# A change to a kernel

A Trainium2 kernel in raw Bass. Each change is traced through the code before it is run; then its result is given, and at the end why.

## The inputs

The reference program's inputs, by name, type and shape:

~~~text
L0_attn_hidden_states: float32 [4, 512, 512]
L0_attn_attention_mask: int32 [2, 1024]
L0_attn_ln_g: float32 [512]
L0_attn_ln_b: float32 [512]
L0_attn_Wq: float32 [512, 512]
L0_attn_bq: float32 [512]
L0_attn_Wqa: float32 [512, 512]
L0_attn_bqa: float32 [512]
L0_attn_Wk: float32 [512, 512]
L0_attn_bk: float32 [512]
L0_attn_Wka: float32 [512, 512]
L0_attn_bka: float32 [512]
L0_attn_Wv: float32 [512, 512]
L0_attn_bv: float32 [512]
L0_ffn_gate_w: int32 [2048, 512]
L0_ffn_gate_scale: float32 [2048]
L0_ffn_up_w: int32 [2048, 512]
L0_ffn_up_scale: float32 [2048]
L0_ffn_down_w: int32 [512, 2048]
L0_ffn_down_scale: float32 [512]
L1_attn_Wq: float32 [512, 2048]
L1_attn_Wk: float32 [512, 2048]
L1_attn_Wv: float32 [512, 2048]
L1_attn_Wz: float32 [512, 2048]
L1_attn_Wa: float32 [512, 16]
L1_attn_Wb: float32 [512, 16]
L1_attn_conv_q_w: float32 [2048, 4]
L1_attn_conv_k_w: float32 [2048, 4]
L1_attn_conv_v_w: float32 [2048, 4]
L1_attn_norm_w: float32 [2048]
L1_attn_Wout: float32 [2048, 512]
L1_ffn_Wg: float32 [8, 512, 512]
L1_ffn_Wu: float32 [8, 512, 512]
L1_ffn_Wd: float32 [8, 512, 512]
L1_ffn_Wr: float32 [512, 8]
L1_ffn_temperature: float32 [1]
~~~

## The kernel

This version passes the check below. Parts that the changes do not touch are left out, as marked.

~~~python
import math
from contextlib import ExitStack, contextmanager
import numpy as np
import concourse.bass as bass
from concourse import mybir
F32 = mybir.dt.float32
F32R = mybir.dt.float32r
I32 = mybir.dt.int32
ALU = mybir.AluOpType
ACT = mybir.ActivationFunctionType
AX = mybir.AxisListType
P = 128
BATCH, SEQ, HID = 4, 512, 512
TOK = BATCH * SEQ
KC = HID // P
NTT = TOK // P
TPB = SEQ // P
HEADS, HDIM, LAGS = 16, 128, 4
INNER = 2048
EXPERTS, EXPERT_WIDTH = 8, 512
UNIT = 256
FPU = UNIT // P
LN_EPS = 1e-5
# ... lines 24 to 27 left out
def product(pe, out, left, right, first=True, last=True):
# ... lines 29 to 35 left out
class Sems:
    def __init__(self, nc, prefix):
        self.nc, self.prefix = nc, prefix
# ... lines 39 to 48 left out
class Chain:
    def __init__(self, eng, sem):
        self.eng, self.sem, self.n = eng, sem, 0
# ... lines 52 to 55 left out
def until(eng, sem, value):
    if not isinstance(value, int) or value > 0:
        eng.wait_ge(sem, value)
class Pooled:
    NAMES = ("q", "k", "qa", "v", "ka")
    SUM, FIRST, SECOND, GAINED, TOTAL = range(5)
    def __init__(self, nc, mem, places, banks, norms):
        sem = Sems(nc, "pool")
        self.mem, (self.first, self.norm) = mem, norms
        self.x_tok, self.ident, self.half = mem["x_tok"], mem["ident"], mem["minus_half"][:, 0:TPB]
        by_chunk = lambda what: places[what].rearrange("p (k n) -> p k n", n=SEQ)
        self.w_hi, self.w_lo = ({n: by_chunk(f"w_{n}_{part}") for n in self.NAMES} for part in ("hi", "lo"))
# ... lines 68 to 74 left out
        self.col, self.scaled, self.ones = places["col"], places["scaled"], places["ones"]
        self.banks, self.pair, self.other = banks
# ... lines 77 to 91 left out
        self.s_t, self.s_hf, self.s_hhi, self.s_hlo = sem("t"), sem("hf"), sem("hhi"), sem("hlo")
# ... lines 93 to 100 left out
    def step(self, kind, b, m, n):
        return b * len(self.order[kind]) + self.order[kind][n, m]
# ... lines 103 to 114 left out
    def row(self, b, t):
        return self.x_tok[:, (b * TPB + t) * HID:(b * TPB + t + 1) * HID]
# ... lines 117 to 172 left out
    def feature(self, act, b, k):
        act.wait_ge(self.s_t, b * KC + k + 1)
        bank = (self.pair + self.other)[k] if b == 0 else self.pair[k % 2]
        act.activation(self.hf(k), bank.rearrange("p (t n) -> p t n", n=P), ACT.Identity, bias=self.column(1, k),
                       scale=self.column(0, k)).then_inc(self.s_hf, 1)
# ... lines 178 to 205 left out
    def exponential(self, act, kind, b, m):
# ... lines 207 to 212 left out
        act.activation(self.expw[:, m, :], self.banks[m], ACT.Exp, bias=self.scaled[:, n:n + 1],
                       scale=1.0 / math.sqrt(HID)).then_inc(self.s_ev, 1)
    def inverses(self, act, kind, b, ms):
# ... lines 216 to 222 left out
        for m in ms:
            act.wait_ge(self.s_inv[kind], self.inverted(b, m, 0) + 1)
            act.activation(self.inverse(kind, b, m), self.inverse(kind, b, m), ACT.Exp,
                           scale=-1.0).then_inc(self.s_inv[kind], 1)
# ... lines 227 to 287 left out
    def totals(self, dve, kind, b, ms):
        every = self.ones.to_broadcast([P, SEQ])
        for m in ms:
            c = self.out[kind][:, m, :]
            self.own(dve, kind, b, m, self.GAINED)
            dve.tensor_tensor_scan(c, every, c, 0.0, ALU.mult, ALU.subtract).then_inc(self.s_step[kind], 1)
    def add_back(self, dve, b, t, banks):
        dve.wait_ge(self.s_b, b * TPB + t + 1)
        dve.tensor_tensor(self.row(b, t), self.row(b, t), banks[t], ALU.add).then_inc(self.s_add, 1)
# ... lines 297 to 300 left out
class Turn:
    def __init__(self, nc, name, mem):
        sem = Sems(nc, name)
        self.mem = mem
        self.s_turn, self.s_hi, self.s_lo = sem("turn"), sem("hi"), sem("lo")
        self.banks = {}
    def turn(self, pe, g, banks, s_row=None, free=None, tiles=range(TPB)):
        self.banks[g] = banks
        for t in tiles:
            if s_row is not None:
                pe.wait_ge(s_row, g * TPB + t + 1)
# ... lines 312 to 322 left out
    def high(self, act, g, tiles=range(TPB)):
        for t in tiles:
            act.wait_ge(self.s_turn, g * TPB + t + 1)
            act.activation(self.place("xT_hi", g, t), self.turned(g, t), ACT.Copy).then_inc(self.s_hi, 1)
    def low(self, dve, g, tiles=range(TPB)):
        for t in tiles:
            dve.wait_ge(self.s_hi, g * TPB + t + 1)
            dve.tensor_tensor(self.place("xT_lo", g, t), self.turned(g, t), f32(self.place("xT_hi", g, t)),
                              ALU.subtract).then_inc(self.s_lo, 1)
class Norm:
    def __init__(self, nc, ctx, name, mem):
        sem = Sems(nc, name)
        self.mem = mem
        small = lambda what, shape: ctx.enter_context(nc.sbuf_tensor(f"{name}_{what}", shape, F32))
        self.stats, self.mv = small("stats", [P, TPB, 6]), small("mv", [P, TPB, 2])
        self.std, self.rstd = small("std", [P, TPB]), small("rstd", [P, TPB])
        self.s_stat, self.s_std, self.s_row = sem("stat"), sem("std"), sem("row")
    def of(self, g, n):
        return g * (2 * TPB + 1) + n
    def row(self, g, t):
        return self.mem["x_tok"][:, (g * TPB + t) * HID:(g * TPB + t + 1) * HID]
    def statistics(self, dve, g):
        for t in range(TPB):
            self.statistic(dve, g, t)
        self.aggregate(dve, g)
    def statistic(self, dve, g, t):
        dve.bn_stats(self.stats[:, t, :], self.row(g, t)).then_inc(self.s_stat, 1)
    def aggregate(self, dve, g):
        for t in range(TPB):
            dve.wait_ge(self.s_stat, self.of(g, t + 1))
            dve.bn_aggr(self.mv[:, t, :], self.stats[:, t, :]).then_inc(self.s_stat, 1)
        dve.wait_ge(self.s_stat, self.of(g, 2 * TPB))
        dve.tensor_scalar(self.std[:, :], self.mv[:, :, 1], LN_EPS, None, ALU.add).then_inc(self.s_stat, 1)
    def root(self, pool, g):
        pool.wait_ge(self.s_stat, self.of(g, 2 * TPB + 1))
        pool.tensor_tensor(self.rstd[:, :], self.std[:, :], self.mem["minus_half"][:, 0:TPB],
                           ALU.pow).then_inc(self.s_std, 1)
    def normalise(self, dve, g):
        dve.wait_ge(self.s_std, g + 1)
        for t in range(TPB):
# ... lines 363 to 379 stand in the diff
            dve.bn_aggr(self.mv[:, t, :], self.stats[:, t, :]).then_inc(self.s_stat, 1)
        dve.wait_ge(self.s_stat, self.of(g, 2 * TPB))
        dve.tensor_scalar(self.cols(self.std, g), self.mv[:, :, 1], LN_EPS, None, ALU.add).then_inc(self.s_stat, 1)
        dve.tensor_scalar(self.cols(self.mean, g), self.mv[:, :, 0], -1.0, None, ALU.mult).then_inc(self.s_stat, 1)
    def root(self, pool, g):
        pool.wait_ge(self.s_stat, self.of(g, 2 * TPB + 2))
        pool.tensor_tensor(self.cols(self.rstd, g), self.cols(self.std, g), self.mem["minus_half"][:, 0:TPB],
                           ALU.pow).then_inc(self.s_std, 1)
        pool.wait_ge(self.s_std, 2 * g + 1)
        pool.tensor_tensor(self.cols(self.bias, g), self.cols(self.mean, g), self.cols(self.rstd, g),
                           ALU.mult).then_inc(self.s_std, 1)
# ... lines 391 to 399 stand in the diff
        sem = Sems(nc, name)
        self.x_tok, self.xT_hi, self.xT_lo = mem["x_tok"], mem["xT_hi"], mem["xT_lo"]
        self.quantised, self.expert_weight = scales is not None, expert_weight
        if scales is not None:
            self.scale_gate, self.scale_up, self.scale_down = scales
        self.flat, self.w_hi, self.w_lo = places["raw"], places["w_hi"], places["w_lo"]
        self.gated, self.inner = places["gated"], places["inner"]
        self.in_hi, self.in_lo = places["in_hi"], places["in_lo"]
        self.G, self.U, self.D = banks
        self.s_raw = [sem("raw0"), sem("raw1")]
        self.s_deq, self.s_whi, self.s_wlo = sem("deq"), sem("whi"), sem("wlo")
        self.s_g, self.s_u, self.s_silu, self.s_h = sem("g"), sem("u"), sem("silu"), sem("h")
        self.s_hhi, self.s_hlo, self.s_d, self.s_acc = sem("hhi"), sem("hlo"), sem("d"), sem("acc")
# ... lines 413 to 416 left out
    def dequantise(self, dve, u):
        flat = self.flat[u % 2]
        dve.wait_ge(self.s_raw[u % 2], (u // 2 + 1) * 48)
        for m in range(2):
            dve.tensor_scalar(flat[m], flat[m].bitcast(I32), 128.0, None, ALU.subtract).then_inc(self.s_deq, 1)
# ... lines 422 to 426 left out
    def split_hi(self, act, u, mats=range(3)):
        for m in mats:
# ... lines 429 to 432 left out
            act.activation(self.w_hi[u % 2][m], self.flat[u % 2][m], ACT.Copy).then_inc(self.s_whi, 1)
    def split_lo(self, pool, u, mats=range(3)):
        for m in mats:
            pool.wait_ge(self.s_whi, u * 3 + m + 1)
            pool.tensor_tensor(self.w_lo[u % 2][m], self.flat[u % 2][m], f32(self.w_hi[u % 2][m]),
                               ALU.subtract).then_inc(self.s_wlo, 1)
    def gate_up(self, pe, u, t, halves=range(FPU)):
        p = u % 2
        if t == 0:
            pe.wait_ge(self.s_wlo, u * 3 + 2)
        for f in halves:
            r = u * self.CH + t * FPU + f
            until(pe, self.s_h, r - 1)
            for m, (out, done) in enumerate(((self.G, self.s_g), (self.U, self.s_u))):
                left = [(self.w_hi[p][m][:, k * UNIT + f * P:k * UNIT + (f + 1) * P],
                         self.w_lo[p][m][:, k * UNIT + f * P:k * UNIT + (f + 1) * P]) for k in range(KC)]
                right = [(self.xT_hi[t][:, k, :], self.xT_lo[t][:, k, :]) for k in range(KC)]
                product(pe, out[f], left, right).then_inc(done, 1)
    def down(self, pe, u, t, free=None, banks=None):
        p, s = u % 2, u * BATCH + t
        if t == 0:
            pe.wait_ge(self.s_wlo, u * 3 + 3)
        pe.wait_ge(self.s_hlo, (s + 1) * FPU)
        for tt in range(TPB):
            until(pe, self.s_acc, s * TPB + tt - (TPB - 1))
            if free is not None:
                free(tt)
            at = slice(tt * P, (tt + 1) * P)
            left = [(self.in_hi[t % 2][:, f, at], self.in_lo[t % 2][:, f, at]) for f in range(FPU)]
# ... lines 462 to 467 stand in the diff
        until(act, self.s_h, r - 1)
        if self.quantised:
            ins = act.activation(self.gated[f], self.G[f], ACT.Silu,
                                 scale=self.scale_gate[:, u * FPU + f:u * FPU + f + 1])
        else:
            ins = act.activation(self.gated[f], self.G[f], ACT.Silu)
        ins.then_inc(self.s_silu, 1)
    def inner_hi(self, act, u, t, f):
        act.wait_ge(self.s_h, u * self.CH + t * FPU + f + 1)
        until(act, self.s_d, (u * BATCH + t - 1) * TPB)
        act.activation(self.in_hi[t % 2][:, f, :], self.inner[f], ACT.Copy).then_inc(self.s_hhi, 1)
    def inner_lo(self, pool, u, t, f):
        pool.wait_ge(self.s_hhi, u * self.CH + t * FPU + f + 1)
        pool.tensor_tensor(self.in_lo[t % 2][:, f, :], self.inner[f], f32(self.in_hi[t % 2][:, f, :]),
                           ALU.subtract).then_inc(self.s_hlo, 1)
    def chunk(self, dve, u, t, f):
        r = u * self.CH + t * FPU + f
        dve.wait_ge(self.s_silu, r + 1)
        dve.wait_ge(self.s_u, r + 1)
        until(dve, self.s_hlo, r - 1)
        if self.quantised:
            ins = dve.scalar_tensor_tensor(self.inner[f], self.U[f], self.scale_up[:, u * FPU + f:u * FPU + f + 1],
                                           self.gated[f], op0=ALU.mult, op1=ALU.mult)
# ... lines 491 to 498 stand in the diff
            until(dve, self.s_acc, s - (TPB - 1))
            j = t * TPB + tt
            row = self.x_tok[:, j * HID:(j + 1) * HID]
            if self.expert_weight is None:
                ins = dve.tensor_tensor(row, out, row, ALU.add)
            else:
                e = j * EXPERTS + u * UNIT // EXPERT_WIDTH
                ins = dve.scalar_tensor_tensor(row, out, self.expert_weight[:, e:e + 1], row,
                                               op0=ALU.mult, op1=ALU.add)
            ins.then_inc(self.s_acc, 1)
    def added(self, eng, u, t):
        eng.wait_ge(self.s_acc, (u * BATCH + t + 1) * TPB)
class Projection:
    def __init__(self, nc, name, mem, w, n, by_token, n_tok, w_f, parts, rows, banks, scale=None, by_feature=None):
        sem = Sems(nc, name)
        self.mem, self.w, self.n, self.n_tok, self.scale = mem, w, n, n_tok, scale
        self.by_token, self.by_feature = by_token, by_feature
        self.w_f, (self.w_hi, self.w_lo), self.rows = w_f, parts, rows
        self.prod, self.turned = banks
        self.s_w, self.s_hi, self.s_lo = sem("w"), sem("hi"), sem("lo")
        self.s_p, self.s_r, self.s_t, self.s_c = sem("p"), sem("r"), sem("t"), sem("c")
        if by_feature is not None:
            self.s_out = sem("out")
    def load(self, sp):
        sp.dma_start(self.w_f, self.w).then_inc(self.s_w, 16)
    def split_hi(self, act):
        act.wait_ge(self.s_w, 16)
        act.activation(self.w_hi, self.w_f, ACT.Copy).then_inc(self.s_hi, 1)
    def split_lo(self, pool):
        pool.wait_ge(self.s_hi, 1)
        pool.tensor_tensor(self.w_lo, self.w_f, f32(self.w_hi), ALU.subtract).then_inc(self.s_lo, 1)
# ... lines 530 to 537 left out
    def row(self, act, b):
        act.wait_ge(self.s_p, b + 1)
        if b:
            act.wait_ge(self.s_t, b)
            if self.by_feature is not None:
                act.wait_ge(self.s_out, 16 * b)
        act.activation(self.rows, self.prod, ACT.Copy).then_inc(self.s_r, 1)
    def store(self, sp, b):
# ... lines 546 to 556 left out
    def take(self, dve, first, last):
# ... lines 558 to 561 left out
        else:
            dve.tensor_scalar(self.by_token[:, cols], self.turned[:, cols], self.scale, None,
                              ALU.mult).then_inc(self.s_c, 1)
class Route:
    CENTER, LOWER, UPPER = 1.0 / math.e, 0.5 - math.log(4.0 / 3.0), 0.5
    def __init__(self, nc, ctx, logits, temperature, number):
        sem = Sems(nc, "route")
        def small(what, shape):
            return ctx.enter_context(nc.sbuf_tensor(f"route_{what}", shape, F32))[:, :]
        self.num, self.temp, self.inv_t = small("num", [P, EXPERTS]), small("temp", [P, 1]), small("inv_t", [P, 1])
        self.s_in, self.s_own, self.s_t = sem("in"), sem("own"), sem("t")
        self.s_inh, self.s_dist, self.s_exp = sem("inh"), sem("dist"), sem("exp")
        self.out = logits.rearrange("p (j e) -> p j e", e=EXPERTS)
        self.temperature, self.number = temperature, number
    def place(self, views):
        tiles = [t.rearrange("p (j e) -> p j e", e=EXPERTS) for t in views[:9]]
        self.inh, self.dist, self.zone, self.wz, self.fb, self.key, self.picked, self.both, self.left = tiles
# ... lines 579 to 584 left out
        act.activation(self.inh, self.out, ACT.Sigmoid, scale=self.inv_t).then_inc(self.s_inh, 1)
# ... lines 586 to 588 left out
        act.activation(self.wz, self.dist, ACT.Exp, scale=-1.0 / 0.1).then_inc(self.s_exp, 1)
        act.activation(self.fb, self.dist, ACT.Exp, scale=-1.0 / 0.3).then_inc(self.s_exp, 1)
# ... lines 591 to 593 left out
    def vector(self, dve):
        inh, dist, zone, wz, fb, out = self.inh, self.dist, self.zone, self.wz, self.fb, self.out
        key, picked, both, left = self.key, self.picked, self.both, self.left
# ... lines 597 to 599 left out
        step = Chain(dve, self.s_own).link
# ... lines 601 to 603 left out
        step(dve.scalar_tensor_tensor(zone, inh, UPPER, zone, op0=ALU.is_le, op1=ALU.mult))
# ... lines 605 to 635 left out
class Step:
    def __init__(self, s):
        self.s, self.head, self.b = s, s // BATCH, s % BATCH
        self.wbuf, self.ybuf, self.rbuf = self.head % 2, s % 2, s % 4
def layers(nc, mem, a, lag_b, saved, store):
    x_tok, ident = mem["x_tok"], mem["ident"]
# ... lines 642 to 648 left out
    EUNITS = EXPERTS * EXPERT_WIDTH // UNIT
# ... lines 650 to 652 left out
    with phase(nc) as ctx:
        small = lambda what, n: ctx.enter_context(nc.sbuf_tensor(what, [P, n], F32))[:, :]
# ... lines 655 to 664 left out
        MAT = KC * HID
        small("spacing_of_rows", 336)
        early = overlay("pool", [(f"{what}_{part}", MAT, F32R) for what in ("w_qa", "w_v", "w_ka", "m")
                                 for part in ("hi", "lo")])
        for g in range(BATCH):
            for what in ("xT_hi", "xT_lo"):
                rows = ctx.enter_context(nc.sbuf_tensor(f"{what}{g}", [P, KC, SEQ], F32R))
                mem.setdefault(what, []).append(rows[:, :, :])
        xT_hi, xT_lo = mem["xT_hi"], mem["xT_lo"]
        scale_down = overlay("dense", [("scale_down", HID, F32)])["scale_down"]
# ... lines 675 to 684 stand in the diff
                          + [(what, MAT, F32) for what in ("xn", "kf", "mixed", "vf", "res", "qf")]
                          + [(what, MAT, F32R) for what in ("h_hi", "h_lo")]
                          + [("expw", MAT, F32), ("col", 7 * KC, F32), ("scaled", 2 * KC, F32), ("ones", 1, F32)]})
            norm_x = ScalarNorm(nc, room, "norm_x", mem)
        ffn = overlay("ffn", [(f"{what}{p}{m}", WIDTH, dt) for p in range(2)
                              for what, dt in (("raw", F32), ("w_hi", F32R), ("w_lo", F32R)) for m in range(3)]
                      + [(f"{what}{f}", SEQ, F32) for what in ("gated", "inner") for f in range(FPU)]
                      + [(f"{what}{r}", FPU * SEQ, F32R) for what in ("in_hi", "in_lo") for r in range(2)])
# ... lines 693 to 732 left out
        D = [T, O, OP0, OP1]
# ... lines 734 to 739 left out
        experts = Gated(nc, "experts", mem, places, gated_banks, expert_weight=expert_weight)
        factors = Projection(nc, "factors", mem, a["head_factors"], 2 * HEADS, lag_a, HEADS, w_f, factor_parts,
                             factor_rows, OP, scale=0.5, by_feature=lag_b)
# ... lines 743 to 751 left out
        s_silu, s_sz = sem("silu"), sem("sz")
# ... lines 753 to 763 left out
        s_y, s_yhi, s_ylo = sem("y"), sem("yhi"), sem("ylo")
        s_op, s_acc = sem("op"), sem("acc")
        s_mean, s_root = sem("mean"), sem("root")
        s_res, s_with = [sem("res0"), sem("res1")], sem("with")
        s_store = sem("store")
        def slots():
            for s in range(STEPS):
# ... lines 771 to 776 stand in the diff
            def _(sp):
                rows_of = lambda t, g: t[:, g * TPB * HID:(g + 1) * TPB * HID]
                def load_head(head):
                    for n in range(4):
                        sp.dma_start(raw[n], a["head_weights"][head, :, n * HW:(n + 1) * HW]).then_inc(s_raw, 16)
                    sp.dma_start(raw_out, a["head_out"][head, :, :]).then_inc(s_raw, 16)
                def factor_row(st):
                    row = st.head + HEADS
                    sp.dma_start(b_row[:, 0:SEQ], lag_b[row:row + 1, st.b * SEQ:(st.b + 1) * SEQ]
                                 .to_broadcast([P, SEQ])).then_inc(s_b, 16)
                def save(g):
                    sp.wait_ge(norm1.s_row, g * TPB + TPB)
                    if g > 1:
                        sp.wait_ge(s_save, g * 16)
                    sp.dma_start(rows_of(saved, g), rows_of(x_tok, g)).then_inc(s_save, 16)
                def load_residual(g):
                    for t in range(TPB):
                        j = g * TPB + t
                        sp.dma_start(residual[g % 2][t], saved[:, j * HID:(j + 1) * HID]).then_inc(s_res[g % 2], 16)
                pool_w = {n: a["w_" + n] for n in Pooled.NAMES}
                for t in range(TPB):
                    sp.dma_start(pooled.row(0, t), a["x"][0, t * P:(t + 1) * P, :]).then_inc(pooled.s_first[t], 16)
                pooled.load_weight(sp, pool_w, "q")
                sp.dma_start(ident[:, :], a["identity"]).then_inc(pooled.s_small, 16)
                sp.dma_start(pooled.col, a["columns"]).then_inc(pooled.s_small, 16)
# ... lines 802 to 866 left out
                sp.wait_ge(s_with, 2 * TPB)
                load_residual(3)
                sp.wait_ge(s_with, BATCH * TPB)
                sp.wait_ge(router.s_t, BATCH)
                sp.wait_ge(s_move2, STEPS * 32)
                experts.load(sp, 1, expert_w)
# ... lines 873 to 883 stand in the diff
                    left = [(head_hi[st.wbuf][n][:, k * HDIM:(k + 1) * HDIM], head_lo[st.wbuf][n][:, k * HDIM:(k + 1) * HDIM])
                            for k in range(KC)]
                    product(pe, out, left, [(xT_hi[st.b][:, k, :], xT_lo[st.b][:, k, :]) for k in range(KC)]).then_inc(done, 1)
                def out_projection(st, tiles):
                    if st.b == 0:
                        pe.wait_ge(s_wlo, st.head * 5 + 5)
                    pe.wait_ge(s_ylo, st.s + 1)
                    for t in tiles:
                        until(pe, s_acc, st.s * TPB + t - 1)
# ... lines 893 to 938 left out
                def early_turn(k):
# ... lines 940 to 942 left out
                    elif k == 2:
                        turn0.turn(pe, 0, [A, B, A, B], norm0.s_row, lambda t: pe.wait_ge(turn0.s_lo, t - 1), (2, 3))
# ... lines 945 to 948 left out
                turn0.turn(pe, 1, D, norm0.s_row, lambda t: pe.wait_ge(pooled.s_add, (BATCH - 2) * TPB + t + 1))
# ... lines 950 to 1057 left out
                pe.wait_ge(experts.s_h, FPU)
# ... lines 1059 to 1062 left out
                pe.wait_ge(s_acc, STEPS * TPB)
                router.product_row(pe, 0)
                pe.wait_ge(experts.s_h, 2 * FPU)
# ... lines 1066 to 1069 left out
                experts.gate_up(pe, 0, 2)
                router.turn_row(pe, 1)
                router.product_row(pe, 2)
                pe.wait_ge(experts.s_h, 3 * FPU)
                turn2.turn(pe, 3, [A, S0, S1, B], norm_2.s_row)
                router.turn_row(pe, 2)
                pe.wait_ge(turn2.s_lo, BATCH * TPB)
                router.product_row(pe, 3)
                router.turn_row(pe, 3)
                pe.wait_ge(s_osq, STEPS)
                experts.down(pe, 0, 0, free=lambda tt: pe.wait_ge(*(None, None, (router.s_r, BATCH), (router.s_c, 1))[tt])
# ... lines 1081 to 1094 stand in the diff
                    act.wait_ge(s_raw, head * 80 + 80)
                    for n in mats:
                        if n < 4:
                            act.activation(head_hi[buf][n], raw[n], ACT.Copy).then_inc(s_whi, 1)
                        else:
                            act.activation(wo_hi[buf], raw_out, ACT.Copy).then_inc(s_whi, 1)
                def weight(st, n, j):
                    return at(conv_t, st.head * (3 * LAGS) + n * LAGS + j)
                def step(layer, u, t):
                    for f in range(FPU):
                        layer.silu(act, u, t, f)
                        layer.inner_hi(act, u, t, f)
                def gates(st):
# ... lines 1108 to 1111 left out
                    for t in range(TPB):
                        tok = st.b * TPB + t
                        last = act.activation(gate[:, t, :], b_row[:, t * P:t * P + BAND], ACT.Tanh,
                                              scale=at(lag_a, st.head + tok * HEADS))
                    last.then_inc(s_gate, 1)
                def normed_values(st):
# ... lines 1118 to 1120 left out
                    for t in range(TPB):
                        last = act.activation(values[:, t * HDIM:(t + 1) * HDIM], T[:, t * P:(t + 1) * P], ACT.Copy,
                                              scale=at(rnorm[st.rbuf], 2 * t + 1))
# ... lines 1124 to 1132 left out
                def sum_squares(st):
                    act.wait_ge(s_ot, st.s + 1)
                    for t in range(TPB):
                        tok = st.b * TPB + t
                        last = act.activation(T[:, t * P:(t + 1) * P], T[:, t * P:(t + 1) * P], ACT.Square,
                                              scale=at(rnorm[st.rbuf], 2 * t), accum_out=at(ssum, st.head + tok * HEADS))
# ... lines 1139 to 1147 left out
                for n, c in ((0, 3), (1, 5)):
                    act.activation(pooled.scaled[:, n * KC:(n + 1) * KC], pooled.col[:, c * KC:(c + 1) * KC], ACT.Copy,
                                   scale=1.0 / math.sqrt(HID))
# ... lines 1151 to 1244 left out
                for f, l1, l2, l3 in slots():
# ... lines 1246 to 1268 left out
                    act.activation(c1, A, ACT.Copy, scale=weight(f, 0, TAPS)).then_inc(s_tap, 1)
# ... lines 1270 to 1276 left out
                    act.activation(c2, B, ACT.Copy, scale=weight(f, 1, TAPS)).then_inc(s_tap, 1)
# ... lines 1278 to 1291 left out
                    act.activation(cv, A, ACT.Copy, scale=weight(f, 2, TAPS)).then_inc(s_tap, 1)
# ... lines 1293 to 1317 left out
                for f in range(FPU):
                    experts.silu(act, 0, 2, f)
                router.row(act, 2)
                turn2.high(act, 3)
                router.row(act, 3)
                act.wait_ge(router.s_c, 1)
                route.scalar(act)
                for f in range(FPU):
                    experts.inner_hi(act, 0, 2, f)
                experts.silu(act, 0, 3, 0)
                act.wait_ge(s_op, STEPS * TPB)
                act.wait_ge(s_with, BATCH * TPB)
                experts.split_hi(act, 1, (0, 1))
                experts.silu(act, 0, 3, 1)
# ... lines 1332 to 1343 stand in the diff
                def split_head(head, buf, mats):
                    for n in mats:
                        pool.wait_ge(s_whi, head * 5 + (n + 1))
                        if n < 4:
                            pool.tensor_tensor(head_lo[buf][n], raw[n], f32(head_hi[buf][n]),
                                               ALU.subtract).then_inc(s_wlo, 1)
                        else:
                            pool.tensor_tensor(wo_lo[buf], raw_out, f32(wo_hi[buf]), ALU.subtract).then_inc(s_wlo, 1)
                def step(layer, u, t):
                    for f in range(FPU):
                        layer.inner_lo(pool, u, t, f)
                def mean_root(n, first, last):
                    pool.wait_ge(s_mean, 2 * n)
                    cols = slice(first * TPB, (last + 1) * TPB)
                    pool.tensor_tensor(ms[:, cols], ms[:, cols], half[:, cols], ALU.pow).then_inc(s_root, 1)
# ... lines 1359 to 1428 left out
                for f, l1, l2, l3 in slots():
# ... lines 1430 to 1435 left out
                    pool.tensor_tensor(r1, c1, cos, ALU.mult).then_inc(s_cos, 1)
                    pool.wait_ge(s_c2, f.s * TAPS + TAPS)
                    until(pool, s_move2, f.s * 32)
                    pool.tensor_tensor(r2, c2, cos, ALU.mult).then_inc(s_cos, 1)
# ... lines 1440 to 1442 left out
                    pool.tensor_tensor(squares[0], squares[0], squares[1], ALU.add).then_inc(s_pair, 1)
                    pool.wait_ge(s_n2, f.s + 1)
                    pool.tensor_tensor(rnorm[f.rbuf], norm2, half[:, 0:2 * TPB], ALU.pow).then_inc(s_rn, 1)
                mean_root(1, 0, 2)
                norm_2.root(pool, 0)
                norm_2.root(pool, 1)
                mean_root(2, 3, 3)
                router.split_lo(pool)
                experts.inner_lo(pool, 0, 0, 0)
                norm_2.root(pool, 2)
                experts.inner_lo(pool, 0, 0, 1)
                norm_2.root(pool, 3)
                step(experts, 0, 1)
# ... lines 1456 to 1469 stand in the diff
                    for f in range(FPU):
                        layer.chunk(dve, u, t, f)
                def normed(norm, g):
                    norm.statistics(dve, g)
                    norm.normalise(dve, g)
                def tap(n, st, src, out, shift, done):
                    until(dve, done, st.s * TAPS + shift - 1)
                    wj = at(conv_t, st.head * (3 * LAGS) + n * LAGS + TAPS - shift)
                    dve.scalar_tensor_tensor(out[:, shift:], src[:, 0:SEQ - shift], wj, out[:, shift:],
                                             op0=ALU.mult, op1=ALU.add).then_inc(done, 1)
                def accumulate(st, t):
                    row = x_tok[:, (st.b * TPB + t) * HID:(st.b * TPB + t + 1) * HID]
                    dve.wait_ge(s_op, st.s * TPB + t + 1)
                    if st.head == 0:
                        dve.wait_ge(s_save, max(st.b + 1, 2) * 16)
                        dve.tensor_scalar(row, OP[t % 2], at(rnorm[st.rbuf], 2 * t), None, ALU.mult).then_inc(s_acc, 1)
                    else:
                        until(dve, s_acc, st.s * TPB + t - 1)
                        dve.scalar_tensor_tensor(row, OP[t % 2], at(rnorm[st.rbuf], 2 * t), row,
                                                 op0=ALU.mult, op1=ALU.add).then_inc(s_acc, 1)
                def gains(st):
                    dve.wait_ge(s_gate, st.s + 1)
                    dve.scalar_tensor_tensor(gate[:, :, :], gate[:, :, :], 1.0,
                                             band_t.unsqueeze(1).to_broadcast([P, TPB, BAND]),
                                             op0=ALU.add, op1=ALU.mult).then_inc(s_gain, 1)
                def probabilities(st):
# ... lines 1496 to 1498 left out
                    dve.tensor_tensor(prob[:, :, :], gate[:, :, :], scores[:, :, 0:BAND], ALU.mult).then_inc(s_prob, 1)
                def gated_output(st):
                    dve.wait_ge(s_sz, st.s + 1)
                    dve.wait_ge(s_mix, st.s + 1)
                    dve.scalar_tensor_tensor(O, O, at(norm_t, st.head), zs, op0=ALU.mult, op1=ALU.mult).then_inc(s_y, 1)
                def y_low(st):
                    dve.wait_ge(s_yhi, st.s + 1)
                    until(dve, s_op, (st.s - 1) * TPB)
                    dve.tensor_tensor(y_lo[st.ybuf], O, f32(y_hi[st.ybuf]), ALU.subtract).then_inc(s_ylo, 1)
                def mean_squares(n, first, last):
# ... lines 1509 to 1511 left out
                    dve.tensor_reduce(ms[:, cols], of_heads, AX.X, ALU.add).then_inc(s_mean, 1)
                    dve.wait_ge(s_mean, 2 * n - 1)
                    dve.tensor_scalar(ms[:, cols], ms[:, cols], 1.0 / (HEADS * HDIM), RMS_EPS,
                                      ALU.mult, ALU.add).then_inc(s_mean, 1)
                def with_residual(g):
                    dve.wait_ge(s_res[g % 2], (g // 2 + 1) * 16 * TPB)
                    dve.wait_ge(s_root, 2 if g == BATCH - 1 else 1)
                    dve.wait_ge(s_acc, ((HEADS - 1) * BATCH + g + 1) * TPB)
                    for t in range(TPB):
                        row = norm_2.row(g, t)
                        dve.scalar_tensor_tensor(row, row, at(ms, g * TPB + t), residual[g % 2][t],
                                                 op0=ALU.mult, op1=ALU.add).then_inc(s_with, 1)
# ... lines 1524 to 1622 left out
                for f, l1, l2, l3 in slots():
# ... lines 1624 to 1658 left out
                    dve.tensor_tensor(cross1, c2, sin, ALU.mult).then_inc(s_cross, 1)
# ... lines 1660 to 1663 left out
                    dve.tensor_tensor(r1, r1, cross1, ALU.subtract).then_inc(s_r1, 1)
                    dve.wait_ge(s_cos, f.s * 2 + 2)
                    dve.wait_ge(s_cross, f.s * 2 + 1)
                    dve.tensor_tensor(r2, r2, cross2, ALU.add).then_inc(s_r2, 1)
# ... lines 1668 to 1673 left out
                    dve.tensor_reduce(norm2, S1.rearrange("p (a n) -> p a n", n=HDIM // 2), AX.X,
                                      ALU.add).then_inc(s_sum, 1)
# ... lines 1676 to 1710 left out
                experts.chunk(dve, 0, 1, 0)
                norm_2.normalise(dve, 3)
                experts.chunk(dve, 0, 1, 1)
                turn2.low(dve, 2)
                chunks_of(experts, 0, 2)
                turn2.low(dve, 3)
                router.take(dve, 0, 3)
                dve.wait_ge(router.s_c, 1)
                route.vector(dve)
# ... lines 1720 to 1738 stand in the diff
    with ExitStack() as ctx:
        mem = {}
        for name, shape in (("x_tok", [P, NTT * HID]), ("ident", [P, P]), ("minus_half", [P, NTT])):
            mem[name] = ctx.enter_context(nc.sbuf_tensor(name, shape, F32))
        layers(nc, mem, a, lag_b, saved, out)
def kernel(**inputs):
    import concourse.bacc as bacc
# ... lines 1746 to 1807 left out
~~~

## The check

Each version is built for the chip and then run in the instruction-level simulator with its race detector on. The run must end, and the outputs must be finite and agree with the reference within bounds. A version can fail by a data race, a semaphore race, a deadlock, NaN or inf, wrong values, a read of memory that it has not written, or a refusal by the build. The simulator fills memory that was never written with NaN and refuses most reads of bytes that still belong to an earlier tile.

## Change 1, to the kernel above

~~~diff
--- before.py
+++ after.py
@@ -363,17 +363,19 @@
             dve.tensor_scalar(self.row(g, t), self.row(g, t), self.mv[:, t, 0:1], self.rstd[:, t:t + 1],
                               ALU.subtract, ALU.mult).then_inc(self.s_row, 1)
 class ScalarNorm(Norm):
-    def __init__(self, nc, ctx, name, mem):
+    def __init__(self, nc, ctx, name, mem, batches=BATCH):
         sem = Sems(nc, name)
-        self.mem = mem
+        self.mem, self.batches = mem, batches
         small = lambda what, shape: ctx.enter_context(nc.sbuf_tensor(f"{name}_{what}", shape, F32))
         self.stats, self.mv = small("stats", [P, TPB, 6]), small("mv", [P, TPB, 2])
-        self.std, self.mean, self.rstd, self.bias = (small(n, [P, NTT])[:, :] for n in ("std", "mean", "rstd", "bias"))
+        self.std, self.mean, self.rstd, self.bias = (small(n, [P, batches * TPB])[:, :] for n in ("std", "mean", "rstd", "bias"))
         self.s_stat, self.s_std, self.s_row = sem("stat"), sem("std"), sem("row")
     def of(self, g, n):
         return g * (2 * TPB + 2) + n
     def cols(self, t, g):
-        return t[:, g * TPB:(g + 1) * TPB]
+        return t[:, self.col(g, 0):self.col(g, TPB)]
+    def col(self, g, t):
+        return g % self.batches * TPB + t
     def aggregate(self, dve, g):
         for t in range(TPB):
             dve.wait_ge(self.s_stat, self.of(g, t + 1))
@@ -391,9 +393,36 @@
     def normalise(self, act, g, out=None, done=None):
         act.wait_ge(self.s_std, 2 * g + 2)
         for t in range(TPB):
-            j = g * TPB + t
+            j = self.col(g, t)
             act.activation(self.row(g, t) if out is None else out[:, t, :], self.row(g, t), ACT.Identity,
                            bias=self.bias[:, j:j + 1], scale=self.rstd[:, j:j + 1]).then_inc(done or self.s_row, 1)
+    def tile_statistics(self, dve, g, t):
+        j, n = self.col(g, t), self.of(g, 4 * t)
+        self.statistic(dve, g, t)
+        dve.wait_ge(self.s_stat, n + 1)
+        dve.bn_aggr(self.mv[:, t, :], self.stats[:, t, :]).then_inc(self.s_stat, 1)
+        dve.wait_ge(self.s_stat, n + 2)
+        dve.tensor_scalar(self.std[:, j:j + 1], self.mv[:, t, 1:2], LN_EPS, None, ALU.add).then_inc(self.s_stat, 1)
+        dve.tensor_scalar(self.mean[:, j:j + 1], self.mv[:, t, 0:1], -1.0, None, ALU.mult).then_inc(self.s_stat, 1)
+    def tile_root(self, pool, g, t, bias=True):
+        j = self.col(g, t)
+        pool.wait_ge(self.s_stat, self.of(g, 4 * t + 4))
+        pool.tensor_tensor(self.rstd[:, j:j + 1], self.std[:, j:j + 1], self.mem["minus_half"][:, 0:1],
+                           ALU.pow).then_inc(self.s_std, 1)
+        if bias:
+            pool.wait_ge(self.s_std, 2 * g + 2 * t + 1)
+            pool.tensor_tensor(self.bias[:, j:j + 1], self.mean[:, j:j + 1], self.rstd[:, j:j + 1],
+                               ALU.mult).then_inc(self.s_std, 1)
+    def tile_normalise(self, act, g, t):
+        j = self.col(g, t)
+        act.wait_ge(self.s_std, 2 * g + 2 * t + 2)
+        act.activation(self.row(g, t), self.row(g, t), ACT.Identity, bias=self.bias[:, j:j + 1],
+                       scale=self.rstd[:, j:j + 1]).then_inc(self.s_row, 1)
+    def tile_close(self, dve, g, t):
+        j = self.col(g, t)
+        dve.wait_ge(self.s_std, 2 * g + 2 * t + 1)
+        dve.tensor_scalar(self.row(g, t), self.row(g, t), self.mv[:, t, 0:1], self.rstd[:, j:j + 1],
+                          ALU.subtract, ALU.mult).then_inc(self.s_stat, 1)
 class Gated:
     CH, ROWS = FPU * BATCH, BATCH * TPB
     def __init__(self, nc, name, mem, places, banks, scales=None, expert_weight=None):
@@ -462,6 +491,33 @@
             right = [(self.w_hi[p][2][:, f * HID:(f + 1) * HID], self.w_lo[p][2][:, f * HID:(f + 1) * HID])
                      for f in range(FPU)]
             product(pe, (banks or self.D)[tt], left, right).then_inc(self.s_d, 1)
+    def close(self, pe, u, t):
+        p, s = u % 2, u * BATCH + t
+        w_hi, w_lo = ([w[p][2][:, f * HID:(f + 1) * HID] for f in range(FPU)] for w in (self.w_hi, self.w_lo))
+        def low(tt, f):
+            return pe.matmul(self.D[tt], self.in_lo[t % 2][:, f, tt * P:(tt + 1) * P], w_hi[f], start=False,
+                             stop=f == FPU - 1)
+        def high(tt, f):
+            left = self.in_hi[t % 2][:, f, tt * P:(tt + 1) * P]
+            pe.matmul(self.D[tt], left, w_hi[f], start=f == 0, stop=False)
+            pe.matmul(self.D[tt], left, w_lo[f], start=False, stop=False)
+        pe.wait_ge(self.s_hlo, (s + 1) * FPU - 1)
+        for tt in range(2):
+            until(pe, self.s_acc, s * TPB + tt - (TPB - 1))
+            high(tt, 0)
+            low(tt, 0)
+        pe.wait_ge(self.s_hhi, (s + 1) * FPU)
+        for tt in range(2):
+            high(tt, 1)
+        pe.wait_ge(self.s_hlo, (s + 1) * FPU)
+        for tt in range(2):
+            low(tt, 1).then_inc(self.s_d, 1)
+        for tt in range(2, TPB):
+            until(pe, self.s_acc, s * TPB + tt - (TPB - 1))
+            for f in range(FPU):
+                high(tt, f)
+                last = low(tt, f)
+            last.then_inc(self.s_d, 1)
     def silu(self, act, u, t, f):
         r = u * self.CH + t * FPU + f
         act.wait_ge(self.s_g, r + 1)
@@ -491,8 +547,8 @@
         else:
             ins = dve.tensor_tensor(self.inner[f], self.U[f], self.gated[f], ALU.mult)
         ins.then_inc(self.s_h, 1)
-    def add(self, dve, u, t, banks=None):
-        for tt in range(TPB):
+    def add(self, dve, u, t, banks=None, tiles=range(TPB)):
+        for tt in tiles:
             out = (banks or self.D)[tt]
             s = (u * BATCH + t) * TPB + tt
             dve.wait_ge(self.s_d, s + 1)
@@ -675,10 +731,11 @@
         lag_a, ssum, expert_weight = small("lag_a", NTT * HEADS), small("ssum", NTT * HEADS), small("expert_weight", NTT * EXPERTS)
         ms = small("ms", NTT)
         scale_gate, scale_up = small("scale_gate", UNITS * FPU), small("scale_up", UNITS * FPU)
-        norm1, norm_2, norm3 = (Norm(nc, ctx, f"norm{n}", mem) for n in (1, 2, 3))
+        norm1, norm_2 = (Norm(nc, ctx, f"norm{n}", mem) for n in (1, 2))
+        norm3 = ScalarNorm(nc, ctx, "norm3", mem, 2)
         norm0 = ScalarNorm(nc, ctx, "norm0", mem)
         route = Route(nc, ctx, expert_weight, a["temperature"], a["numbers"])
-        small("spacing", 168 - TPB * (6 + 2) - 4 * NTT)
+        small("spacing", 152 - TPB * (6 + 2) - 4 * NTT)
         with ExitStack() as room:
             early.update({what: room.enter_context(nc.sbuf_tensor(f"pool_{what}", [P, words], dt))[:, :] for what, words, dt in
                           [(f"w_{n}_{part}", MAT, F32R) for n in ("q", "k") for part in ("hi", "lo")]
@@ -771,6 +828,7 @@
                 yield [Step(s - back) if s >= back else None for back in range(4)]
         def at(t, col):
             return t[:, col:col + 1]
+        last_unit, last_batch = EUNITS - 1, BATCH - 1
         last_step, before_last, third = Step(END), Step(END - 1), Step(END - 2)
         with nc.Block() as block:
             @block.sync
@@ -873,11 +931,18 @@
                 for u in range(2, EUNITS):
                     sp.wait_ge(experts.s_wlo, (u - 1) * 3)
                     experts.load(sp, u, expert_w)
-                for g in range(BATCH):
+                for g in range(BATCH - 1):
                     sp.wait_ge(norm3.s_row, g * TPB + TPB)
                     sp.dma_start(store.rearrange("(j p) n -> p j n", p=P)[:, g * TPB:(g + 1) * TPB, :],
                                  rows_of(x_tok, g).rearrange("p (j n) -> p j n", n=HID)).then_inc(s_store, 16)
-                sp.wait_ge(s_store, 16 * BATCH)
+                for t in range(TPB):
+                    j = (BATCH - 1) * TPB + t
+                    if t < TPB - 1:
+                        sp.wait_ge(norm3.s_row, j + 1)
+                    else:
+                        sp.wait_ge(norm3.s_stat, norm3.of(BATCH - 1, 4 * TPB + 1))
+                    sp.dma_start(store[j * P:(j + 1) * P, :], x_tok[:, j * HID:(j + 1) * HID]).then_inc(s_store, 16)
+                sp.wait_ge(s_store, 16 * (BATCH - 1 + TPB))
             @block.tensor
             def _(pe):
                 def projection(st, n, out, done):
@@ -1081,14 +1146,21 @@
                              if tt > 1 else None)
                 experts.gate_up(pe, 0, 3)
                 experts.down(pe, 0, 1)
-                for u in range(EUNITS):
+                for u in range(last_unit):
                     for t in range(2 if u == 0 else 0, BATCH):
                         if t + 1 < BATCH:
                             if u or t > 2:
                                 experts.gate_up(pe, u, t + 1)
-                        elif u + 1 < EUNITS:
+                        else:
                             experts.gate_up(pe, u + 1, 0)
                         experts.down(pe, u, t)
+                for t in range(last_batch):
+                    experts.gate_up(pe, last_unit, t + 1, (0,))
+                    if t < last_batch - 1:
+                        experts.gate_up(pe, last_unit, t + 1, (1,))
+                    experts.down(pe, last_unit, t)
+                experts.gate_up(pe, last_unit, last_batch, (1,))
+                experts.close(pe, last_unit, last_batch)
             @block.scalar
             def _(act):
                 def split_head(head, buf, mats):
@@ -1332,12 +1404,23 @@
                 experts.split_hi(act, 1, (2,))
                 for f in range(FPU):
                     experts.inner_hi(act, 0, 3, f)
-                for u in range(1, EUNITS):
+                for u in range(1, last_unit):
                     for t in range(BATCH):
                         step(experts, u, t)
-                        if t == 1 and u + 1 < EUNITS:
+                        if t == 1:
                             act.wait_ge(experts.s_d, u * BATCH * TPB)
                             experts.split_hi(act, u + 1)
+                step(experts, last_unit, 0)
+                step(experts, last_unit, 1)
+                for t in (2, 3):
+                    experts.silu(act, last_unit, t, 0)
+                    experts.inner_hi(act, last_unit, t, 0)
+                    norm3.normalise(act, t - 2)
+                    experts.silu(act, last_unit, t, 1)
+                    experts.inner_hi(act, last_unit, t, 1)
+                norm3.normalise(act, last_batch - 1)
+                for t in range(TPB - 1):
+                    norm3.tile_normalise(act, last_batch, t)
             @block.gpsimd
             def _(pool):
                 half = mem["minus_half"]
@@ -1456,14 +1539,21 @@
                 step(experts, 0, 2)
                 experts.split_lo(pool, 1)
                 step(experts, 0, 3)
-                for u in range(1, EUNITS):
+                for u in range(1, last_unit):
                     for t in range(BATCH):
                         step(experts, u, t)
-                        if t == 1 and u + 1 < EUNITS:
+                        if t == 1:
                             experts.split_lo(pool, u + 1)
-                        if u == EUNITS - 1 and t:
-                            norm3.root(pool, t - 1)
-                norm3.root(pool, BATCH - 1)
+                step(experts, last_unit, 0)
+                step(experts, last_unit, 1)
+                norm3.root(pool, 0)
+                step(experts, last_unit, 2)
+                norm3.root(pool, 1)
+                experts.inner_lo(pool, last_unit, last_batch, 0)
+                norm3.root(pool, 2)
+                experts.inner_lo(pool, last_unit, last_batch, 1)
+                for t in range(TPB):
+                    norm3.tile_root(pool, last_batch, t, t < TPB - 1)
             @block.vector
             def _(dve):
                 def chunks_of(layer, u, t):
@@ -1720,19 +1810,27 @@
                 experts.add(dve, 0, 0)
                 chunks_of(experts, 0, 3)
                 experts.add(dve, 0, 1)
-                for u in range(EUNITS):
+                for u in range(last_unit):
                     for t in range(2 if u == 0 else 0, BATCH):
                         if t + 1 < BATCH:
                             if u or t > 2:
                                 chunks_of(experts, u, t + 1)
-                        elif u + 1 < EUNITS:
+                        else:
                             chunks_of(experts, u + 1, 0)
-                        if u == EUNITS - 1 and t:
-                            experts.added(dve, u, t - 1)
-                            normed(norm3, t - 1)
                         experts.add(dve, u, t)
-                experts.added(dve, EUNITS - 1, BATCH - 1)
-                normed(norm3, BATCH - 1)
+                for t in range(last_batch):
+                    experts.chunk(dve, last_unit, t + 1, 0)
+                    if t < last_batch - 1:
+                        experts.chunk(dve, last_unit, t + 1, 1)
+                    experts.add(dve, last_unit, t)
+                    experts.added(dve, last_unit, t)
+                    norm3.statistics(dve, t)
+                experts.chunk(dve, last_unit, last_batch, 1)
+                for t in range(TPB):
+                    experts.add(dve, last_unit, last_batch, tiles=(t,))
+                    dve.wait_ge(experts.s_acc, (last_unit * BATCH + last_batch) * TPB + t + 1)
+                    norm3.tile_statistics(dve, last_batch, t)
+                norm3.tile_close(dve, last_batch, TPB - 1)
 def program(nc, a, out):
     lag_b = nc.dram_tensor("lag_b_scratch", [2 * HEADS, TOK], F32, kind="Internal").ap()
     saved = nc.dram_tensor("residual_scratch", [P, NTT * HID], F32, kind="Internal").ap()
~~~

### Trace

1. Hunks in order.
- `ScalarNorm` takes `batches`. The tensors `std`, `mean`, `rstd`, `bias` become `[P, batches*TPB]`, and columns are found by `g % batches`.
- New methods `tile_statistics`, `tile_root`, `tile_normalise`, `tile_close`, on `s_stat`, `s_std`, `s_row`.
- New `Gated.close`, an interleaved `down` on `D[0..3]`. `add` takes `tiles`.
- `norm3` becomes a `ScalarNorm` with 2 batches; `spacing` goes from 168 to 152 words less the same terms.
- SP stores the last batch by tile.
- PE, ACT, Pool and DVE peel off expert unit 15 (EUNITS = 8·512/256 = 16, so `last_unit` = 15, `last_batch` = 3).

2. Column arithmetic. `g % self.batches * TPB + t` parses as (g%b)·4+t. With b=4 it gives the former columns, so norm0 and norm_x are unchanged. For norm3, g=0 and 2 use columns 0..3, and g=1 and 3 use columns 4..7. Width is 8, so nothing is out of bounds.

3. Space. Old norm3: 96+32+16+16 bytes. New: 96+32+4·32 = 256 bytes. Raw growth is 24 words against 16 released from `spacing`. If a 16-byte tensor occupies 32 bytes, the old total was 192 bytes and growth is exactly 64 bytes, which is 16 words. Otherwise net growth, after the 16 words released, is 32 bytes. `spacing` stays positive: 152−32−64 = 56. The full total cannot be formed from the printed lines.

4. `s_stat` counts. `of(g,n)` = 10g+n. For g=0..2 the statistics give 4+4+2 = 10 each, reaching 30. For g=3, tile t starts at 30+4t: `bn_stats` to +1, `bn_aggr` to +2, then std and mean to +4. The waits `n + 1`, `n + 2` and Pool's `of(g, 4 * t + 4)` match. After t=3 the value is 46; `tile_close` makes it 47, and SP waits `of(3, 17)` = 47. Only DVE increments it.

5. `s_std` counts. `root` gives 2 per batch, 6 after g=2. `tile_root` t=0 waits 7 and reaches 8; t=2 reaches 12; t=3 with `bias` False reaches 13. ACT waits 8, 10, 12 for t=0..2. `tile_close` waits 6+6+1 = 13. All are met, by Pool alone.

6. `s_row` and `s_store`. ACT raises `s_row` by 4 for g=0..2, to 12, then to 13, 14, 15. SP waits 4, 8, 12, 13, 14, 15, and the last tile comes by `s_stat`. Seven DMAs add 112, and the final wait is 16·(3+4) = 112, so only the full sum is awaited. The rows `store[j*P:(j+1)*P, :]` match the `(j p) n` layout.

7. Does g=2 overwrite columns 0..3 too early? DVE writes std and mean for g=2 after `chunk(15,2,1)`, which waits for silu(2,1). ACT issues that silu after `norm3.normalise(act, 0)` has waited `s_std` ≥ 2, so Pool's reads of std and mean for g=0 are complete. Pool's `root(2)` overwrites rstd and bias, which ACT reads in normalise(0). Pool runs inner_lo(3,0) first; that waits for `s_hhi` from inner_hi(3,0), which sits behind normalise(0) on ACT's queue. The Trainium skill's PSUM page calls the ScalarE queue strict FIFO. The reuse is ordered.

8. Does g=3 overwrite columns 4..7 too early? DVE's `tile_statistics` follows chunk(3,1), which needs silu(3,1). ACT issues it after normalise(1) waited `s_std` ≥ 4, so root(1)'s reads are done. Pool's `tile_root` follows inner_lo(3,1), which waits for inner_hi(3,1), behind normalise(1). Closed by `s_hhi`.

9. Rows. `add` at (15,3,t) raises `s_acc` to 253+t, and the DVE waits (63)·4+t+1 = 253+t before `bn_stats`. ACT rewrites row(3,t) only after `s_std`, which follows `s_stat`, so the DVE read is over. Row(3,3) is rewritten by the DVE in `tile_close`; it reads `mv[:, 3, 0:1]`, awaited by `n + 2`, and rstd column 7. For g=0..2 the same chain holds from `added` through `root` to `normalise`. Formulas agree: rstd·x + (−mean·rstd) against (x−mean)·rstd.

10. `close`, u=15, t=3, s=63. It waits `s_hlo` ≥ 127, so inner_lo(3,0) is done, and through it inner_hi(3,0). For tt=0, 1 it waits `s_acc` ≥ 249, 250; add(15,2,tt) reaches 248+tt+1, exactly the read that frees `D[tt]`. Then `s_hhi` ≥ 128 precedes the f=1 high matmuls and `s_hlo` ≥ 128 the f=1 low ones. Could the interleaved groups clear each other? Each `D[tt]` is [P,512] in fp32, a whole bank, so D[0] and D[1] have separate zero regions. `start=f == 0` falls only on the first matmul of each bank, and `low` stops on f=1. `s_d` reaches 253, 254, then 255, 256 in tt order, which `add` expects. Down-weights were awaited at down(15,0).

11. Deadlock. PE: gate_up(15,1), down 0, gate_up(15,2), down 1, gate_up(3,0), down 2, gate_up(3,1), close. DVE: chunks of 1, add 0, stats 0, chunks of 2, add 1, stats 1, chunk(3,0), add 2, stats 2, chunk(3,1), then tiles. ACT's normalise(0) needs root(0), which Pool issues after step 1 and which needs stats 0; stats 0 needs only chunks of 1 and down 0, and ACT has issued those silus.

12. Next trip: normalise(1) sits between inner_hi(3,0) and silu(3,1). It needs root(1), after Pool's step 2, and stats 1, which precede chunk(3,0) on the DVE. chunk(3,1) needs silu(3,1), behind normalise(1): satisfied. Pool's root(2) needs stats 2, before chunk(3,1) and after down 2, which needs inner_lo of step 2 only. inner_lo(3,1) then follows; add of tile 0 needs close, which needs it. ACT's normalise(2) needs root(2). No cycle appears. Had chunk(3,1) stood before add 2, stats 2 would still not depend on it; the split only shortens waiting.

13. G and U reuse. gate_up(3,1), r=127, waits `s_h` ≥ 126, so chunk(2,1) has read U[1] and silu has read G[1]. inner_hi(3,0) waits `s_d` ≥ 62·4, so down(15,1) has left `in_hi[1]`. Unit 15's weights: u=14, t=1 still calls `split_hi(act, 15)` and `split_lo(pool, 15)`.

14. Operands. Pool `pow` and `mult` on SBUF [P,1] columns are legal, and no PSUM is touched. The ACT Identity form already exists. `minus_half[:, 0:1]` belongs to the existing constant.

15. Forecast. The riskiest new access is Pool rewriting norm3's shared rstd and bias columns; the inner_hi to inner_lo `s_hhi` wait closes it. Counts, banks and queue orders all agree, so a pass is expected, with the unseen space total as the remaining doubt.

Verdict before the run: it passes the check (chance of passing: 88 in 100).

### Result

The version passed the check. It also gave the right result on a Trainium2 chip.

## Why change 1 passed

A near version failed with a semaphore race:

~~~text
SemaphoreRace: DVE (I-30748) increments semaphore 108:norm3_row from 15 to 16 and is not ordered after SP (I-897)'s wait for it >= 12, which can be met by Activation (I-22195) (incremented it to 9), Activation (I-22196) (incremented it to 10), Activation (I-22197) (incremented it to 11), Activation (I-22198) (incremented it to 12) and also by Activation (I-22195) (incremented it to 9), Activation (I-22196) (incremented it to 10), Activation (I-22197) (incremented it to 11) and this update: on hardware the wait may pass after either.
~~~

From that version to this one:

~~~diff
--- before.py
+++ after.py
@@ -423,5 +423,5 @@
         dve.wait_ge(self.s_std, 2 * g + 2 * t + 1)
         dve.tensor_scalar(self.row(g, t), self.row(g, t), self.mv[:, t, 0:1], self.rstd[:, j:j + 1],
-                          ALU.subtract, ALU.mult).then_inc(self.s_row, 1)
+                          ALU.subtract, ALU.mult).then_inc(self.s_stat, 1)
 class Gated:
     CH, ROWS = FPU * BATCH, BATCH * TPB
@@ -938,5 +938,8 @@
                 for t in range(TPB):
                     j = (BATCH - 1) * TPB + t
-                    sp.wait_ge(norm3.s_row, j + 1)
+                    if t < TPB - 1:
+                        sp.wait_ge(norm3.s_row, j + 1)
+                    else:
+                        sp.wait_ge(norm3.s_stat, norm3.of(BATCH - 1, 4 * TPB + 1))
                     sp.dma_start(store[j * P:(j + 1) * P, :], x_tok[:, j * HID:(j + 1) * HID]).then_inc(s_store, 16)
                 sp.wait_ge(s_store, 16 * (BATCH - 1 + TPB))
~~~

The easiest place to break is the signal that tells SP the last batch's tiles may be stored. Tiles 0 to 2 are finished by ACT in `tile_normalise`, tile 3 by DVE in `tile_close`. In the near version both engines raised `norm3_row`: ACT through 15, DVE `from 15 to 16`.

SP's `wait_ge(norm3.s_row, g * TPB + TPB)` at g=2 wants 12. The message says ACT's increments to 9, 10, 11 plus the DVE update can also meet it. The code shows why nothing orders DVE later. `tile_close` waits only `s_std` ≥ 13, raised by Pool. Pool's chain reaches ACT through inner_lo(3,1) and inner_hi(3,1). `norm3.normalise(act, last_batch - 1)`, which makes 9 to 12, comes after that on ACT's queue. By count, SP could then store batch 2 with one row tile unnormalised; no run shows such a store.

In this version `tile_close` ends in `.then_inc(self.s_stat, 1)`, and SP's last wait is `norm3.of(BATCH - 1, 4 * TPB + 1)` = 47. DVE alone raises `s_stat` (46 after the tile statistics, 47 after `tile_close`), and ACT alone raises `s_row`. Each wait has one set of increments that can meet it. The rule, that a wait must not be reachable by alternative unordered increments, is the message's.

The trace in hindsight. The pass was reached by sound counts, though the place where the near version broke was barely tested. Steps 4 and 6 hold the deciding facts: "Only DVE increments it", and "ACT raises `s_row`" with the last tile by `s_stat`; neither step says why one engine per semaphore matters here. Step 15 put the main risk in the rstd and bias columns instead.

Step 12 is false in "stats 2 would still not depend on it". DVE's queue is in order, so stats 2 would stand behind a `chunk(3,1)` issued earlier. That order was not run in this version.

Step 10 rests on left-out lines for the four `D` banks being separate, since `gated_banks` is not printed. The pass settles the space total that step 15 left open.

To carry over. When a change hands the last step of a job to a second engine, check for every waiter on that semaphore whether the new engine's increment could replace an earlier one from the first engine, and not only whether the totals agree.
